# A change to a kernel

A Trainium2 kernel in Tile for eight cores. Each change is traced through the code before it is run; then its result is given, and at the end why.

## The inputs

From the reference program:

~~~python
kernel_name = 'mk_sandwich_d1_jaxref_r8_26290e'
~~~

The reference program's inputs, by name, type and shape, before any split over the cores:

~~~text
L0_attn_x: bfloat16 [4, 1024, 256]
L0_attn_Wq: bfloat16 [2048, 256]
L0_attn_Wk: bfloat16 [512, 256]
L0_attn_Wv: bfloat16 [512, 256]
L0_attn_Wo: bfloat16 [256, 2048]
L0_ffn_gate_w: bfloat16 [256, 64]
L0_ffn_bias: bfloat16 [64]
L0_ffn_w_gate: bfloat16 [64, 256, 96]
L0_ffn_w_up: bfloat16 [64, 256, 96]
L0_ffn_w_down: bfloat16 [64, 96, 256]
L0_ffn_ws_gate: bfloat16 [256, 96]
L0_ffn_ws_up: bfloat16 [256, 96]
L0_ffn_ws_down: bfloat16 [96, 256]
~~~

## The kernel

This version passes the check below. Parts that the changes do not touch are left out, as marked.

~~~python
import math
import random
import numpy as np
import concourse.bass as bass
from concourse import mybir
from concourse.masks import make_identity
BF = mybir.dt.bfloat16
HF = mybir.dt.float16
I32 = mybir.dt.int32
F32 = mybir.dt.float32
ALU = mybir.AluOpType
ACT = mybir.ActivationFunctionType
G8 = [list(range(8))]
C8 = ("core_a", "core_b", "hbm")
# ... lines 15 to 27 stand in the diff
        "L0_ffn_w_down": (C8, None, None),
    }
class Sched:
    def __init__(self, start):
        self.F = {}
# ... lines 33 to 36 left out
        self.cols = {}
        self.end = 0
# ... lines 39 to 43 left out
    def add(self, prio, gen, kind=None):
        st = [prio, gen, None, self.now, 0, OFFS.get(kind, 0) if kind else 0]
        self._next(st, None)
        self.streams.append(st)
    def _next(self, st, val):
        try:
            st[2] = st[1].send(val)
            st[4] = st[5] + self.rng.random() * NOISE
        except StopIteration:
            st[2] = None
    def _ready(self, st):
        choices, deps, key, opt = st[2]
# ... lines 56 to 61 left out
        for name, rk in opt.get("acq", ()):
# ... lines 63 to 79 left out
        for eng, dur in choices:
            s0 = max(t, self.free.get(eng, 0))
            if eng == "PE" and self.cols.get(int(s0) // TICK - 1, 0) < HOT:
                dur = dur * 1.625
            if best is None or s0 + dur < best[0]:
                best = (s0 + dur, s0, eng, choice)
        return best
    def run(self):
        while True:
# ... lines 89 to 92 left out
            for st in self.streams:
                r = self._ready(st)
                if r is None:
                    continue
                sc = (r[1] + st[4], st[0])
                if best is None or sc < best[0]:
                    best = (sc, st, r)
            assert best is not None, [s[2] for s in self.streams]
            _, st, (end, s0, eng, choice) = best
# ... lines 102 to 108 stand in the diff
                    self.cols[k] = self.cols.get(k, 0) + FILL * 1.95
                    n += 1
                if n:
                    self.filler(n)
                    self.free["PE"] = f
                    if f > s0:
                        end += f - s0
                        s0 = f
            choices, deps, key, opt = st[2]
            self.free[eng] = end
            if "issue" in opt:
                self.free[eng] = s0 + opt["issue"]
            if eng == "PE":
                k = int(end) // TICK
                self.cols[k] = self.cols.get(k, 0) + choices[0][1] * 1.95
            self.end = max(self.end, end)
            end += OUT[eng]
            st[3] = end
            if key is not None:
                self.F[key] = end
            for name, rk in opt.get("acq", ()):
                self.rings[choice[name]][1].extend(rk)
            self.choice = choice
            self.last = end
            self._next(st, eng)
OFFS = {'E': 30, 'mask': 30, 0: 60}
NOISE, SEED = 0, 0
OUT = {"PE": 190, "ACT": 130, "DVE": 130, "POOL": 0, "SP": 0, "NOP": 0}
TICK, HOT = 3413, 3060
FILL = 131
# ... lines 139 to 146 left out
def kernel(tc, ins, outs):
    nc = tc.nc
    x_in, out = ins["L0_attn_x"], outs[0]
    pid = nc.partition_id()
    import contextlib
    with contextlib.ExitStack() as st:
        const = st.enter_context(tc.sbuf_pool(name="const", bufs=1))
        wk = st.enter_context(tc.sbuf_pool(name="work", bufs=2))
        dpool = st.enter_context(tc.sbuf_pool(name="dpool", bufs=NDST))
        pp = st.enter_context(tc.sbuf_pool(name="pp", bufs=NP))
        sm = st.enter_context(tc.sbuf_pool(name="small", bufs=4))
        psS = st.enter_context(tc.psum_pool(name="psS", bufs=NS))
        psO = st.enter_context(tc.psum_pool(name="psO", bufs=2))
        psM = st.enter_context(tc.psum_pool(name="psM", bufs=NM))
        psF = st.enter_context(tc.psum_pool(name="psF", bufs=1))
        nc.scalar.preload_act_table_set("natural_log_exp_and_others")
        EN = mybir.EngineType
        st.enter_context(tc.manual_schedule(engines={EN.PE, EN.Activation, EN.DVE, EN.SP}))
# ... lines 165 to 179 stand in the diff
        nc.gpsimd.memset(dull[:], 0.0)
        identh = const.tile([128, 128], HF, name="identh")
        make_identity(nc, identh[:])
        perm = wk.tile([128, 4, 64], BF, name="perm", tag="hTb")
        nc.gpsimd.memset(perm[:], 0.0)
# ... lines 185 to 190 stand in the diff
        make_identity(nc, identf[:])
        ones = const.tile([128, 128], BF, name="ones")
        nc.gpsimd.memset(ones[:], 1.0)
        cau = const.tile([128, 2, 128], HF, name="cau")
        nc.gpsimd.memset(cau[:], 1.0)
        nc.gpsimd.affine_select(out=cau[:], in_=cau[:], compare_op=ALU.is_ge, fill=0.0, base=0,
                                pattern=[[0, 2], [1, 128]], channel_multiplier=-1)
        tri = const.tile([128, 128], BF, name="tri")
        nc.gpsimd.affine_select(out=tri[:], in_=ones[:], compare_op=ALU.is_gt, fill=0.0, base=0,
                                pattern=[[1, 128]], channel_multiplier=-1)
# ... lines 201 to 209 stand in the diff
        def allgather(dst, src, stream):
            with tc.collective(replica_groups=G8, shared_outs=[dst], sems=1, stream=stream) as cc:
                (recv,) = cc.sems
                inc = cc.remote_dma_broadcast_einops(dst, src, remote_sem=recv, repeat="R p f -> S p R f")
                cc.wait_inc(recv, inc, acquire=[dst])
        def alltoall(dst, src, stream):
            with tc.collective(replica_groups=G8, shared_outs=[dst], sems=1, stream=stream) as cc:
                (recv,) = cc.sems
                inc = cc.remote_dma_broadcast_einops(dst, src, remote_sem=recv, rearrange="R p S f -> S p R f")
                cc.wait_inc(recv, inc, acquire=[dst])
        def new_sched():
            sch = Sched(0)
            sch.ring("s", NS)
            sch.ring("o", 2)
# ... lines 224 to 230 stand in the diff
            sch.spare["m"] = [("s", ("E", 79)), ("o", ("os", NB - 1, 7))]
# ... lines 232 to 238 stand in the diff
                opt["acq"] = [(acq, rk)]
            for ring, k in also:
# ... lines 241 to 246 stand in the diff
            return {"m": psM, "s": psS, "o": psO}[r].tile(*a, name=name, tag=r)
        def evac(eng, out_ap, in_ap):
            if eng == "ACT":
                nc.scalar.copy(out_ap, in_ap)
            else:
                nc.vector.tensor_copy(out_ap, in_ap)
        def ln_stats(src, deps=None):
            stt = sm.tile([128, 6], F32, name="stt", tag="stt")
            yield op("DVE", 335, deps)
# ... lines 256 to 262 left out
            rs = sm.tile([128, 1], F32, name="rs", tag="rs")
            yield op("ACT", 94)
            nc.scalar.activation(out=rs[:], in_=ve[:], func=ACT.Exp, scale=-0.5)
            return mv, rs
        def sigmoid(alloc, src, dur, ring):
            yield op("ACT", dur, None, also=[ring])
            t = alloc()
            nc.scalar.activation(out=t[:], in_=src, func=ACT.Exp, scale=-1.0)
            yield op("ACT", dur)
            nc.scalar.activation(out=t[:], in_=t[:], func=ACT.Ln, bias=1.0)
            yield op("ACT", dur)
# ... lines 274 to 279 left out
        rdall = const.tile([128, 16 * NB], F32, name="rdall")
        redo = const.tile([1, 1], I32, name="redo")
        def reducescatter(dst, src, stream):
            with tc.collective(replica_groups=G8, shared_outs=[dst], shared_ins=[src], sems=1, stream=stream) as cc:
                (recv,) = cc.sems
# ... lines 285 to 292 stand in the diff
            yield op("DVE", 260)
            nc.vector.tensor_scalar(out=hx[:], in0=xt[:, b, :], scalar1=m[:, 0:1], scalar2=r[:], op0=ALU.subtract, op1=ALU.mult)
            yield op("PE", 210, acq="m", rk=[("hm", b)])
# ... lines 296 to 311 stand in the diff
        wsu = const.tile([128, 2, 96], BF, name="wsu")
        wsd = const.tile([96, 256], BF, name="wsd")
        wg = const.tile([128, 8, 2, 96], BF, name="wg")
        wu = const.tile([128, 8, 2, 96], BF, name="wu")
        wd = const.tile([96, 8, 256], BF, name="wd")
        woT = const.tile([128, 16, 2, 128], BF, name="woT")
        gw32 = const.tile([128, 2, 64], F32, name="gw32")
# ... lines 319 to 335 stand in the diff
                    c, h = k // 2, k % 2
# ... lines 337 to 371 stand in the diff
            nc.sync.dma_start(out=wsu[:], in_=ins["L0_ffn_ws_up"][:, :].rearrange("(a p) f -> p a f", p=128))
            nc.sync.dma_start(out=wsd[:], in_=ins["L0_ffn_ws_down"][:, :])
            for k, f in enumerate((
                    lambda: nc.sync.dma_start(out=wg[:].rearrange("p e a f -> p (e a) f"),
                                              in_=ins["L0_ffn_w_gate"][:, :, :].rearrange("e (a p) f -> p (e a) f", p=128)),
                    lambda: nc.sync.dma_start(out=wu[:].rearrange("p e a f -> p (e a) f"),
                                              in_=ins["L0_ffn_w_up"][:, :, :].rearrange("e (a p) f -> p (e a) f", p=128)),
                    lambda: nc.sync.dma_start(out=wd[:], in_=ins["L0_ffn_w_down"][:, :, :].rearrange("e f h -> f e h")))):
                yield op("SP", 2000, [("rope", 0, 1)] if k == 0 else [("PV", 4 * k)], issue=60)
                f()
        qks = {}
        swap_by_dma = [False]
# ... lines 384 to 429 stand in the diff
        sps = {}
        osends = {}
# ... lines 432 to 441 stand in the diff
            for u, (b, c, kb) in enumerate(units):
                lo = 1 if kb == 2 * c + 1 else 0
                yield op("ACT", 478 if lo == 0 else 264, [("S", u)] + ([("PV", u - NP)] if u >= NP else []), key=("E", u))
                P = Ps[u] = pp.tile([128, 2, 2, 128], HF, name="P", tag="P")
                s_ps = sps.pop(u)
                nc.scalar.activation(out=P[:, lo:2].rearrange("p a b t -> p (a b t)"),
                                     in_=s_ps[:, lo:2].rearrange("p a b t -> p (a b t)"), func=ACT.Exp, scale=SCL)
        def g_mask():
            for u, (b, c, kb) in enumerate(units):
                if kb >= 2 * c:
                    z = kb - 2 * c
                    yield op("DVE", 202, [("E", u)], key=("M", u))
                    nc.vector.tensor_tensor(out=Ps[u][:, z], in0=Ps[u][:, z], in1=cau[:], op=ALU.mult)
# ... lines 455 to 463 stand in the diff
                else:
                    yield op("PE", 66 * 2 * n, dep, key=("PV", u))
                P = Ps.pop(u)
                for s in range(2 - n, 2):
# ... lines 468 to 474 stand in the diff
                for i in range(8):
                    c, s = i // 2, i % 2
                    u = 20 * b + c * (c + 1) + 2 * c + s
                    rd = rdall[:, 16 * b + 2 * i:16 * b + 2 * i + 2]
                    yield op("DVE", 77, [("PV", u)], also=[("osend", ("or", b))] if i == 0 else ())
                    if i == 0:
                        osends[b] = wk.tile([128, 8, 256], HF, name="osend", tag="osend")
# ... lines 482 to 484 left out
                    if e == "DVE":
                        nc.vector.tensor_tensor(out=osends[b][:, i, :].rearrange("p (h d) -> p h d", h=2),
                                                in0=o[:, :, 0:128], in1=rd.unsqueeze(2).to_broadcast([128, 2, 128]),
                                                op=ALU.mult)
# ... lines 489 to 493 left out
        def g_shared(b, o):
            yield op("PE", 270, [("hTb", b)], key=("gum", b), acq="m", rk=[("gu", b)])
            gu = psm([96, 2, 128], F32, name="sgu")
# ... lines 497 to 499 left out
            th = yield from sigmoid(lambda: wk.tile([96, 128], F32, name="sth", tag="sth"), gu[:, 0, :], 158, ("sth", ("gu", b)))
# ... lines 501 to 508 left out
        def g_chain(b, group):
# ... lines 510 to 514 left out
            for half in range(2):
                yield op("PE", 530, [("or", b)], key=("oTm", b) if half else None, acq="m", rk=[("oT", b, half)])
                ps = psm([128, 8, 128], HF, name="oTp")
                for k in range(8):
                    hd = half * 8 + k
                    nc.tensor.transpose(ps[:, k, :], of[:, hd * 128:(hd + 1) * 128], identh[:])
                e = yield op(("DVE", "ACT"), (600, 900), key=("oT", b, half), also=() if half else [("oT", ("at2", b))])
                if half == 0:
                    oT = wk.tile([128, 16, 128], HF, name="oT", tag="oT", bufs=1)
                evac(e, oT[:, half * 8:half * 8 + 8, :], ps[:])
            at = None
            for half in range(2):
                if half == 0:
                    yield op("PE", 1050, [("oT", b, 0), ("woT", 3)], acq="m", rk=[("at", b)])
                    at = psm([128, 256], F32, name="at")
                else:
                    yield op("PE", 1050, [("oT", b, 1)], key=("at2", b))
                for hd in range(half * 8, half * 8 + 8):
                    nc.tensor.matmul(at[:], lhsT=oT[:, hd, :], rhs=woT[:, hd].rearrange("p c d -> p (c d)"),
                                     start=(hd == 0), stop=(hd == 15))
            m, r = yield from ln_stats(at[:])
            F["m", b] = sch.end
            yield op("DVE", 452, None, key=("at", b), also=[("xs", ("x1", b))])
            xs = wk.tile([128, 256], F32, name="xs", tag="xs")
            nc.vector.scalar_tensor_tensor(out=xs[:], in0=at[:], scalar=r[:], in1=xt[:, b, :], op0=ALU.mult, op1=ALU.add)
            mr = sm.tile([128, 1], F32, name="mr", tag="mr")
            yield op("DVE", 70, [("m", b)])
            nc.vector.tensor_tensor(out=mr[:], in0=m[:, 0:1], in1=r[:], op=ALU.mult)
            m2, r2 = yield from ln_stats(xs[:], [("at", b)])
# ... lines 544 to 550 stand in the diff
            e = yield op(("ACT", "DVE"), (264, 331), also=[("hT32", ("lg", b))])
            hT32 = wk.tile([128, 2, 128], F32, name="hT32", tag="hT32")
            evac(e, hT32[:], ps[:])
            e = yield op(("DVE", "ACT"), (331, 264), key=("hTb", b), also=[("hTb", ("gum", b))])
# ... lines 555 to 561 stand in the diff
            yield op("ACT", 104, None, key=("ex", b), also=[("rt", ("w", b))])
            ex = sm.tile([128, 64], F32, name="ex", tag="ex", bufs=2)
            nc.scalar.activation(out=ex[:], in_=lg[:], func=ACT.Exp, scale=-1.0)
            yield op("ACT", 307, [("h", b)], key=("msgc", b), also=[("msg", ("A", b))])
            msg = wk.tile([128, 320], BF, name="msg", tag="msg")
            nc.scalar.copy(msg[:, 0:256], h32[:])
            yield op("DVE", 102, [("ex", b)])
            nc.vector.tensor_scalar(out=ex[:], in0=ex[:], scalar1=1.0, scalar2=1e30, op0=ALU.add, op1=ALU.min)
            sc = sm.tile([128, 64], F32, name="sc", tag="sc", bufs=2)
            yield op("DVE", 469)
            nc.vector.reciprocal(sc[:], ex[:])
            sb = sm.tile([128, 64], F32, name="sb", tag="sb", bufs=2)
            yield op("DVE", 135)
            nc.vector.tensor_tensor(out=sb[:], in0=sc[:], in1=bias32[:], op=ALU.add)
            mx = sm.tile([128, 8, 8], F32, name="mx", tag="mx", bufs=2)
# ... lines 577 to 581 left out
            nc.vector.tensor_tensor(out=gs[:], in0=mx[:, :, 0], in1=mx[:, :, 1], op=ALU.add)
# ... lines 583 to 606 left out
            A = wk.tile([128, 8, 320], BF, name="A", tag="A")
            allgather(A[:], msg[:], stream=f"a{b}")
            yield op("DVE", 323, [("h", b)], key=("x1", b))
            o.x1 = wk.tile([128, 256], F32, name="x1", tag="x1", bufs=4)
# ... lines 611 to 624 left out
            key = sm.tile([128, 8, 8], BF, name="key", tag="key")
# ... lines 626 to 629 left out
            OH = wk.tile([128, 8, 48, 8], BF, name="OH", tag=sch.choice["OH"])
# ... lines 631 to 686 left out
            for bb in group:
                yield from g_combine(bb, gid, EO)
                sch.add(PRIO_C, g_finish(bb), bb)
        def g_combine(b, gid, EO):
            o = rests[b]
            for jj in range(4):
                yield op("PE", 786, [("EO", gid, q) for q in range(3)] + [("OT", b, q) for q in range(3)], key=(("ypL", b) if jj == 3 else None), acq="m", rk=[("ys", b, jj)])
                ps = psm([128, 2, 256], F32, name="yp")
                for k in range(2):
                    for q in range(3):
                        nc.tensor.matmul(ps[:, k, :], lhsT=o.OT[:, q, 2 * jj + k, :], rhs=EO[:, q, :], start=(q == 0), stop=(q == 2))
                e = yield op(("ACT", "DVE"), (478, 600), key=("ys", b, jj), also=() if jj else [("ys", ("yr", b))])
                if jj == 0:
                    ys = wk.tile([128, 8, 256], BF, name="ys", tag="ys")
                evac(e, ys[:, 2 * jj:2 * jj + 2, :], ps[:])
            o.ys = ys
        def g_finish(b):
            o = rests[b]
            end = b == NB - 1
            if end:
                yield op("POOL", 2700, [("ys", b, jj) for jj in range(4)], key=("yr", b), issue=100, also=[("d", ("fp", b))])
                yr = dpool.tile([128, 8, 256], BF, name="yr8", tag="d")
                alltoall(yr[:], o.ys[:], stream=f"y{b}")
            else:
                yield op("POOL", RSNS, [("ys", b, jj) for jj in range(4)], key=("yr", b), issue=100, also=[("yr", ("fp", b))])
# ... lines 712 to 718 stand in the diff
                nc.tensor.matmul(ps[:], lhsT=ident[:], rhs=yr[:, k], start=False, stop=(k == parts - 1))
            m, r = yield from ln_stats(ps[:])
            yield op("DVE", 452, None, key=("yn", b), also=[("yn", ("end", b))])
            yn = wk.tile([128, 256], F32, name="yn", tag="yn", bufs=1)
            nc.vector.tensor_scalar(out=yn[:], in0=ps[:], scalar1=m[:, 0:1], scalar2=r[:], op0=ALU.subtract, op1=ALU.mult)
            yield op("DVE", 335, None, key=("end", b), also=[("x2", ("fin", b))])
            x2 = wk.tile([128, 256], BF, name="x2", tag="x2")
            nc.vector.tensor_tensor(out=x2[:], in0=yn[:], in1=o.x1[:], op=ALU.add)
            fin = None
            for k in range(2 if end else 1):
                pr = slice(64 * k, 64 * k + 64) if end else slice(0, 128)
                yield op("POOL", 2300, [("end", b)], key=("fin", b) if k or not end else ("fin0", b), issue=100,
                         also=() if k else [("d", ("out", b))])
                if k == 0:
                    fin = dpool.tile([128, 8, 256], BF, name="fin", tag="d")
                allgather(fin[pr], x2[pr], stream=f"f{b}{k}")
            for k in range(2 if end else 1):
                pr = slice(64 * k, 64 * k + 64) if end else slice(0, 128)
                yield op("SP", 3000, [("fin", b) if k or not end else ("fin0", b)], key=("out", b) if k or not end else None, issue=400)
                nc.sync.dma_start(out=out[b, :, :].rearrange("(r p) f -> p r f", p=128)[pr], in_=fin[pr])
        def g_ot(b, o, OH, W8):
            OHW = None
            for q in range(2):
                yield op("DVE", 835, [("OH", b)], key=("OHW", b, q), also=() if q else [("OHW", ("OTm", b))])
                if q == 0:
                    OHW = wk.tile([128, 8, 48, 8], BF, name="OHW", tag="OHW", bufs=1)
# ... lines 745 to 747 left out
            for q in range(3):
# ... lines 749 to 753 left out
                if q == 0:
                    o.OT = wk.tile([128, 3, 8, 128], BF, name="OT", tag=sch.choice["OT"])
                evac(e, o.OT[:, q], ps[:])
            yield op("NOP", 0, [("bTm", b)], key=("OHr", b))
        def g_guard():
            t1 = sm.tile([128, 16 * NB], F32, name="gd1", tag="gd1", bufs=1)
            yield op("DVE", 130, [("os", NB - 1, 7)])
            nc.vector.tensor_scalar(out=t1[:], in0=rdall[:], scalar1=1e-9, scalar2=None, op0=ALU.is_gt)
            cnt = sm.tile([128, 1], F32, name="gcnt", tag="gcnt", bufs=1)
            yield op("DVE", 200)
            nc.vector.scalar_tensor_tensor(out=t1[:], in0=rdall[:], scalar=RD_MAX, in1=t1[:], op0=ALU.is_le, op1=ALU.mult,
                                           accum_out=cnt[:])
            bad = sm.tile([128, 1], BF, name="gbad", tag="gbad", bufs=1)
            yield op("DVE", 70)
            nc.vector.tensor_scalar(out=bad[:], in0=cnt[:], scalar1=16.0 * NB - 0.5, scalar2=None, op0=ALU.is_lt)
            yield op("PE", 60, None, acq="m", rk=["gbad"])
            ps = psm([128, 16], F32, name="gsum")
            nc.tensor.matmul(ps[:], lhsT=ones[:], rhs=bad[:].to_broadcast([128, 16]), start=True, stop=True)
            gm = sm.tile([128, 16], BF, name="gm", tag="gm", bufs=1)
            yield op("DVE", 100, None, key="gbad")
            nc.vector.tensor_copy(gm[:], ps[:])
            yield op("POOL", 2700, None, issue=100)
            ga = sm.tile([128, 8, 16], BF, name="ga", tag="ga", bufs=1)
            allgather(ga[:], gm[:], stream="guard")
            yield op("DVE", 200)
            gx = sm.tile([1, 1], F32, name="gx", tag="gx", bufs=1)
            nc.vector.tensor_reduce(out=gx[:], in_=ga[0:1].rearrange("p r k -> p (r k)"), op=ALU.max, axis=mybir.AxisListType.X)
            yield op("DVE", 70, None, key="redo")
# ... lines 782 to 797 stand in the diff
                    mx = sm.tile([128, 1], F32, name="smx", tag="gcnt", bufs=1)
                    nc.vector.tensor_reduce(out=mx[:], in_=sx[:, 0:n], op=ALU.max, axis=mybir.AxisListType.X)
                    nm = sm.tile([128, 1], F32, name="snm", tag="gx", bufs=1)
                    nc.vector.tensor_scalar(out=nm[:], in0=mx[:], scalar1=-SCL, scalar2=None, op0=ALU.mult)
                    P = wk.tile([128, 1024], HF, name="Pq", tag="ys")
                    nc.scalar.activation(out=P[:, 0:n], in_=sx[:, 0:n], func=ACT.Exp, scale=SCL, bias=nm[:])
                    ps = psM.tile([128, 8, 128], HF, name="PTp", tag="m")
                    for k in range(i + 1):
                        nc.tensor.transpose(ps[:, k, :], P[:, k * 128:(k + 1) * 128], identh[:])
                    PT = wk.tile([128, 8, 128], HF, name="PT", tag="A")
# ... lines 808 to 814 stand in the diff
                    F["os", b, i] = sch.end
        def after(deps, gen):
            yield op("NOP", 0, deps)
            yield from gen()
        PRIO_C = 10
        GROUPS = [[0, 1], [0, 1], [2], [3]]
        for b in range(NB):
            sch.add(2 * b, g_prep(b))
        sch.add(1, g_weights())
        for b in range(NB):
            sch.add(0, after([("hT", b)] + ([("rope", b - 1, 1)] if b else []) + ([("S", 20 * (b - 1) - 1)] if b >= 2 else []), lambda b=b: g_proj(b)), "proj")
            sch.add(PRIO_C, after([("os", b, 7)], lambda b=b: g_chain(b, GROUPS[b])), b)
        sch.add(7, g_S(), "S")
        sch.add(6, g_E(), "E")
# ... lines 829 to 835 stand in the diff
        sch.free["PE"] = 2700
        sch.run()
        again = nc.values_load(redo[:], skip_runtime_bounds_check_because="used as a branch condition only")
# ... lines 839 to 845 stand in the diff
                F[k] = 0
            swap_by_dma[0] = True
            nc.vector.memset(carry[:], 0.0)
            for b in range(NB):
                for g in (g_prep, g_proj, g_attn_max, lambda b: g_chain(b, [b])):
                    sch.add(1, g(b))
                    sch.run()
~~~

## The check

Each version is built for the chip and then run in the instruction-level simulator with its race detector on. The run must end, and the outputs must be finite and agree with the reference within bounds. A version can fail by a data race, a semaphore race, a deadlock, NaN or inf, wrong values, a read of memory that it has not written, or a refusal by the build. The simulator fills memory that was never written with NaN and refuses most reads of bytes that still belong to an earlier tile. Tile gives a tile its slot at its first write; tiles of one tag take their slots in the order in which the code first writes them, while other ready work may be reordered; a deadlock over slots is found when the kernel is built.

## Change 1, to the kernel above

~~~diff
--- before.py
+++ after.py
@@ -15,13 +15,11 @@
 NB = 4
 EPS = 1e-5
 RD_MAX = 4.0
-NDST, NP, NS, NM = 7, 6, 3, 2
+NDST, NP, NS, NM = 6, 6, 3, 2
 def input_shard_spec():
     return {
         "L0_attn_x": (None, C8, None),
         "L0_attn_Wq": (C8, None),
-        "L0_attn_Wk": (("core_a", "core_b"), None),
-        "L0_attn_Wv": (("core_a", "core_b"), None),
         "L0_attn_Wo": (None, C8),
         "L0_ffn_w_gate": (C8, None, None),
         "L0_ffn_w_up": (C8, None, None),
@@ -102,7 +100,8 @@
             if eng == "PE" and self.filler is not None:
                 f = self.free.get("PE", 0)
                 n = 0
-                while f + FILL <= s0 - 30 and self.cols.get(int(f) // TICK, 0) < HOT + 300:
+                lead = st[2][3].get("hot")
+                while f + FILL <= s0 - (lead or 30) and (lead or self.cols.get(int(f) // TICK, 0) < HOT + 300):
                     hot = self.cols.get(int(f) // TICK - 1, 0) >= HOT
                     f += FILL if hot else FILL * 1.625
                     k = int(f) // TICK
@@ -165,15 +164,15 @@
         xt = const.tile([128, NB, 256], BF, name="xt")
         nc.sync.dma_start(out=xt[:, 0, :], in_=x_in[0, :, :])
         wq = wk.tile([128, 2, 256], BF, name="wq", tag="x1", bufs=4)
-        wkk = wk.tile([128, 256], BF, name="wkk", tag="x2")
-        wv = wk.tile([128, 256], BF, name="wv", tag="x2")
-        nc.scalar.dma_start(out=wkk[:], in_=ins["L0_attn_Wk"][:, :])
+        wkk = wk.tile([128, 4, 256], BF, name="wkk", tag="OH")
+        wv = wk.tile([128, 4, 256], BF, name="wv", tag="OH")
+        nc.scalar.dma_start(out=wkk[:], in_=ins["L0_attn_Wk"][:, :].rearrange("(h d) c -> d h c", h=4))
         nc.sync.dma_start(out=wq[:], in_=ins["L0_attn_Wq"][:, :].rearrange("(h d) c -> d h c", h=2))
-        nc.sync.dma_start(out=wv[:], in_=ins["L0_attn_Wv"][:, :])
-        nc.sync.dma_start(out=xt[:, 1:4, :], in_=x_in[1:4, :, :].rearrange("b p f -> p b f"))
+        nc.sync.dma_start(out=wv[:], in_=ins["L0_attn_Wv"][:, :].rearrange("(h d) c -> d h c", h=4))
         tab = const.tile([128, 2, 1024], HF, name="tab")
         tabd = nc.inline_tensor(_rope_tables().astype(np.float16))
         nc.sync.dma_start(out=tab[:], in_=tabd[:, :, :])
+        nc.sync.dma_start(out=xt[:, 1:4, :], in_=x_in[1:4, :, :].rearrange("b p f -> p b f"))
         epst = const.tile([128, 1], F32, name="epst")
         nc.gpsimd.memset(epst[:], EPS)
         dull = const.tile([128, 256], BF, name="dull")
@@ -185,6 +184,9 @@
         for k, par in enumerate((0, 1, 1, 0)):
             nc.gpsimd.affine_select(out=perm[:, k, :], in_=perm[:, k, :], compare_op=ALU.not_equal, fill=1.0, base=-par,
                                     pattern=[[-2, 64]], channel_multiplier=1)
+        swapm = const.tile([128, 128], HF, name="swapm")
+        nc.gpsimd.tensor_copy(swapm[:, 0:64], identh[:, 64:128])
+        nc.gpsimd.tensor_copy(swapm[:, 64:128], identh[:, 0:64])
         ident = const.tile([128, 128], BF, name="ident")
         make_identity(nc, ident[:])
         identf = const.tile([128, 128], F32, name="identf")
@@ -201,9 +203,9 @@
         iota = const.tile([128, 48, 8], BF, name="iota")
         nc.gpsimd.iota(iota[:], pattern=[[1, 48], [0, 8]], base=-64, channel_multiplier=0,
                        allow_small_or_imprecise_dtypes=True)
-        V1 = [const.tile([128, 8, 129], HF, name=f"V1_{i}") for i in range(2)]
-        for i in range(2):
-            nc.gpsimd.memset(V1[i][:, :, 128:129], 1.0)
+        KV = [const.tile([128, 8, 257], HF, name=f"KV{i}") for i in range(NB)]
+        for i in range(NB):
+            nc.gpsimd.memset(KV[i][:, :, 256:257], 1.0)
         hmms = [const.tile([96, 8, 384], BF, name=f"hmm{i}") for i in range(1)]
         carry = const.tile([128, 8], BF, name="carry")
         nc.gpsimd.memset(carry[:], 0.0)
@@ -224,7 +226,7 @@
             sch.ring("m", NM)
             for name, n in (("d", NDST), ("osend", 2), ("oT", 1), ("xs", 2), ("h32", 2), ("hT32", 2), ("hTb", 2), ("msg", 2),
                             ("A", 2), ("OH", 2), ("bT", 2), ("es", 2), ("hmm", 1), ("EO", 2), ("OT", 2), ("ys", 2),
-                            ("yn", 1), ("OHW", 1), ("yr", 2), ("x2", 2), ("sth", 2), ("rt", 2), ("qk", 2), ("rs", 2)):
+                            ("yn", 1), ("OHW", 1), ("yr", 2), ("x2", 2), ("sth", 2), ("rt", 2), ("qk", 2), ("rs", 2), ("kr", 2), ("ks", 1)):
                 sch.ring(name, n)
             sch.spare["OH"] = [("qk", ("S", 79))]
             sch.spare["OT"] = [("rs", ("rope", NB - 1, 1))]
@@ -232,7 +234,7 @@
             return sch
         sch = new_sched()
         F = sch.F
-        def op(eng, dur, deps=None, key=None, acq=None, rk=(), issue=None, also=()):
+        def op(eng, dur, deps=None, key=None, acq=None, rk=(), issue=None, also=(), hot=None):
             ch = [(eng, dur)] if isinstance(eng, str) else list(zip(eng, dur))
             opt = {}
             if acq:
@@ -241,6 +243,8 @@
                 opt.setdefault("acq", []).append((ring, [k]))
             if issue is not None:
                 opt["issue"] = issue
+            if hot:
+                opt["hot"] = hot
             return ch, deps, key, opt
         def psm(*a, name):
             r = sch.choice["m"]
@@ -285,8 +289,9 @@
                 inc = cc.remote_dma_broadcast_einops(dst, src, remote_sem=recv, reduce="R p S f -> S p f", op=ALU.add)
                 cc.wait_inc(recv, inc, acquire=[dst], acquire_for_writing=[src])
         hT = [None] * NB
-        F["x0"], F["x1"], F["tab"], F["w"], F["wqd"], F["wlate"] = 2300, 5500, 6000, 4700, 4700, 24000
+        F["x0"], F["x1"], F["tab"], F["w"], F["wqd"], F["wvd"] = 2300, 7000, 6500, 4900, 4900, 5500
         TP = 66
+        hms = [None] * NB
         def g_prep(b):
             m, r = yield from ln_stats(xt[:, b, :], ["x0" if b == 0 else "x1"])
             hx = wk.tile([128, 256], HF, name="hx", tag="hx")
@@ -296,16 +301,16 @@
             ps = psm([128, 2, 128], HF, name="hxp")
             for c in range(2):
                 nc.tensor.transpose(ps[:, c, :], hx[:, c * 128:(c + 1) * 128], identh[:])
-            hm_ = wk.tile([128, 256], HF, name="hTm", tag="hTm", bufs=4)
+            hm_ = hms[b] = wk.tile([128, 256], HF, name="hTm", tag="hTm", bufs=4)
             yield op("DVE", 200, key=("hm", b))
             nc.vector.tensor_copy(hm_[:], ps[:].rearrange("p c t -> p (c t)"))
-            yield op("POOL", 2900, key=("hT", b), issue=100, also=[("d", ("V", b, 1))])
+            yield op("POOL", 2900, key=("hT", b), issue=100, also=[("d", ("qp", b))])
             t = dpool.tile([128, 8, 256], HF, name=f"hT{b}", tag="d")
             allgather(t[:], hm_[:], stream=f"h{b}")
             hT[b] = t
         wqT = const.tile([128, 2, 2, 128], BF, name="wqT")
-        wkT = const.tile([128, 2, 128], BF, name="wkT")
-        wvT = const.tile([128, 2, 128], BF, name="wvT")
+        wkvT = wk.tile([128, 2, 2, 4, 128], BF, name="wkvT", tag="A")
+        wkT, wvT = wkvT[:, 0], wkvT[:, 1]
         gw = const.tile([128, 2, 64], BF, name="gw")
         biasb = const.tile([128, 64], BF, name="biasb")
         wsg = const.tile([128, 2, 96], BF, name="wsg")
@@ -319,17 +324,26 @@
         bias32 = const.tile([128, 64], F32, name="bias32")
         SCL = 1.0 / math.sqrt(128.0)
         wqS = wk.tile([128, 2, 2, 128], BF, name="wqS", tag="xs")
-        wkS = wk.tile([128, 2, 128], BF, name="wkS", tag="hTb")
         permN = perm[:, 0:2, :].rearrange("p a d -> p (a d)")
         permS = perm[:, 2:4, :].rearrange("p a d -> p (a d)")
         def g_weights():
+            for c in range(2):
+                yield op("PE", 264, ["w"], acq="s", rk=[("wk_", c)])
+                ps = psS.tile([128, 4, 128], F32, name="wtp", tag="s")
+                for k in range(4):
+                    nc.tensor.matmul(ps[:, k, :], lhsT=wkk[:, k, c * 128:(c + 1) * 128], rhs=permN, start=True, stop=True)
+                e = yield op(("ACT", "DVE"), (478, 600), key=("wk_", c))
+                evac(e, wkT[:, c].rearrange("p h d -> p (h d)"), ps[:].rearrange("p c d -> p (c d)"))
+            F["wk"] = max(F["wk_", 0], F["wk_", 1])
+            sch.add(1, g_weights_q())
+            yield op("PE", 530, ["wvd"], acq="s", rk=["wev"])
+            ps = psS.tile([128, 8, 128], BF, name="wvp", tag="s")
+            for k in range(8):
+                nc.tensor.transpose(ps[:, k, :], wv[:, k % 4, (k // 4) * 128:(k // 4 + 1) * 128], ident[:])
+            e = yield op(("DVE", "ACT"), (600, 900), key="wev")
+            evac(e, wvT.rearrange("p c h d -> p (c h d)"), ps[:].rearrange("p c d -> p (c d)"))
+        def g_weights_q():
             for sw_, pm in ((0, permN), (1, permS)):
-                yield op("PE", 264, ["w"], acq="s", rk=[("wk_", sw_)])
-                ps = psS.tile([128, 2, 128], F32, name="wtp", tag="s")
-                for c in range(2):
-                    nc.tensor.matmul(ps[:, c, :], lhsT=wkk[:, c * 128:(c + 1) * 128], rhs=pm, start=True, stop=True)
-                e = yield op(("ACT", "DVE"), (264, 335), key=("wk_", sw_))
-                evac(e, (wkS if sw_ else wkT)[:].rearrange("p c d -> p (c d)"), ps[:].rearrange("p c d -> p (c d)"))
                 yield op("PE", 264, ["wqd"], acq="s", rk=[("wq_", sw_)])
                 ps = psS.tile([128, 4, 128], F32, name="wtp", tag="s")
                 for k in range(4):
@@ -337,35 +351,63 @@
                     nc.tensor.matmul(ps[:, k, :], lhsT=wq[:, h, c * 128:(c + 1) * 128], rhs=pm, start=True, stop=True)
                 e = yield op(("ACT", "DVE"), (478, 600), key=("wq_", sw_))
                 evac(e, (wqS if sw_ else wqT)[:].rearrange("p c h d -> p (c h d)"), ps[:].rearrange("p c d -> p (c d)"))
-            F["wk"], F["wq"], F["wqs"] = F["wk_", 0], F["wq_", 0], F["wq_", 1]
-            yield op("PE", 264, ["wqd"], acq="s", rk=["wev"])
-            ps = psS.tile([128, 2, 128], BF, name="wvp", tag="s")
+                if not sw_:
+                    F["wq"] = F["wq_", 0]
+            F["wqs"] = F["wq_", 1]
+        def g_kv(b):
+            hm = hms[b]
+            yield op("PE", 530, [("hm", b), "wk"], acq="s", rk=[("kr", b)])
+            ps = psS.tile([128, 4, 128], F32, name="kp", tag="s")
+            for k in range(4):
+                for c in range(2):
+                    nc.tensor.matmul(ps[:, k, :], lhsT=wkT[:, c, k, :], rhs=hm[:, c * 128:(c + 1) * 128], start=(c == 0), stop=(c == 1))
+            e = yield op(("ACT", "DVE"), (478, 600), key=("kr", b), also=[("kr", ("kk", b))])
+            kr = wk.tile([128, 4, 128], HF, name="kr", tag="kr")
+            evac(e, kr[:], ps[:])
+            yield op("PE", 264, acq="s", rk=[("ks", b)])
+            ps = psS.tile([128, 4, 128], F32, name="ksp", tag="s")
+            nc.tensor.matmul(ps[:], lhsT=swapm[:], rhs=kr[:], start=True, stop=True)
+            yield op("DVE", 600, None, key=("ks", b), also=[("ks", ("kk", b))])
+            cosb, sinb = (tab[:, i, bass.ds(pid * 128, 128)].unsqueeze(1).to_broadcast([128, 4, 128]) for i in range(2))
+            ks = wk.tile([128, 4, 128], HF, name="ks", tag="ks", bufs=1)
+            nc.vector.tensor_tensor(out=ks[:], in0=ps[:], in1=sinb, op=ALU.mult)
+            yield op("DVE", 340, [("kr", b), "tab"])
+            nc.vector.tensor_tensor(out=kr[:], in0=kr[:], in1=cosb, op=ALU.mult)
+            yield op("DVE", 620, None, key=("kk", b), also=[("ys", ("KV", b))])
+            kvs = wk.tile([128, 4, 2, 256], HF, name="kvs", tag="ys")
+            nc.vector.tensor_tensor(out=kvs[:, :, :, 0:128], in0=kr[:].unsqueeze(2).to_broadcast([128, 4, 2, 128]),
+                                    in1=ks[:].unsqueeze(2).to_broadcast([128, 4, 2, 128]), op=ALU.add)
+            yield op("PE", 530, [("hm", b), "wev"], acq="s", rk=[("vs", b)])
+            ps = psS.tile([128, 4, 128], F32, name="vp", tag="s")
             for c in range(2):
-                nc.tensor.transpose(ps[:, c, :], wv[:, c * 128:(c + 1) * 128], ident[:])
-            e = yield op(("ACT", "DVE"), (264, 335), key="wev")
-            evac(e, wvT[:].rearrange("p c d -> p (c d)"), ps[:].rearrange("p c d -> p (c d)"))
+                nc.tensor.matmul(ps[:], lhsT=hm[:, c * 128:(c + 1) * 128], rhs=wvT[:, c].rearrange("p h d -> p (h d)"), start=(c == 0), stop=(c == 1))
+            e = yield op(("ACT", "DVE"), (900, 1130), key=("vs", b))
+            evac(e, kvs[:, :, :, 128:256], ps[:].unsqueeze(2).to_broadcast([128, 4, 2, 128]))
+            yield op("POOL", 2900, [("kk", b), ("vs", b)], key=("KV", b), issue=100)
+            alltoall(KV[b][:, :, 0:256], kvs[:].rearrange("p h e f -> p (h e) f"), stream=f"kv{b}")
+        def g_late():
+            yield op("DVE", 130, ["wlate"])
+            nc.vector.tensor_copy(gw32[:], gw[:])
+            yield op("DVE", 130, key="gw32")
+            nc.vector.tensor_copy(bias32[:], biasb[:])
         def g_wo():
             yield op("PE", 264, ["wo"], acq="s", rk=["woS"])
             ps = psS.tile([128, 4, 128], BF, name="wop", tag="s")
             for k in range(4):
                 nc.tensor.transpose(ps[:, k, :], wo[0][:, k % 2, (k // 2) * 128:(k // 2 + 1) * 128], ident[:])
             e = yield op(("ACT", "DVE"), (478, 335), key="woS")
-            woS = wk.tile([128, 512], BF, name="woS", tag="ys")
+            woS = wk.tile([128, 512], BF, name="woS", tag="OT")
             evac(e, woS[:], ps[:].rearrange("p k d -> p (k d)"))
             yield op("POOL", 4300, key=("woT", 3), issue=100)
             allgather(woT[:].rearrange("p (r h) c d -> p r (h c d)", h=2), woS[:], stream="wo")
-            yield op("DVE", 130, ["wlate"])
-            nc.vector.tensor_copy(gw32[:], gw[:])
-            yield op("DVE", 130, key="gw32")
-            nc.vector.tensor_copy(bias32[:], biasb[:])
         wo = []
         def g_loads():
             yield op("SP", 3000, [("hT", 3), ("PV", 1)], key="wo", issue=600)
-            wo.append(wk.tile([128, 2, 256], BF, name="wo", tag="ys"))
+            wo.append(wk.tile([128, 2, 256], BF, name="wo", tag="OT"))
             nc.vector.tensor_copy(wo[0][0:1, 0, 0:2], hT[3][0:1, 0, 0:2])
             nc.sync.dma_start(out=wo[0][:], in_=ins["L0_attn_Wo"][:, :].rearrange("(a p) f -> p a f", p=128))
             nc.gpsimd.memset(hmms[0][:], 0.0)
-            yield op("SP", 2000, None, issue=1500)
+            yield op("SP", 4500, None, key="wlate", issue=1500)
             nc.sync.dma_start(out=gw[:], in_=ins["L0_ffn_gate_w"][:, :].rearrange("(a p) f -> p a f", p=128))
             nc.sync.dma_start(out=biasb[:], in_=ins["L0_ffn_bias"][:].unsqueeze(0).to_broadcast([128, 64]))
             nc.sync.dma_start(out=wsg[:], in_=ins["L0_ffn_ws_gate"][:, :].rearrange("(a p) f -> p a f", p=128))
@@ -384,46 +426,34 @@
         def g_proj(b):
             qk = None
             h = hT[b][:].rearrange("p r (c t) -> p r c t", c=2)
-            v1 = V1[b % 2]
-            base = [("PV", 20 * (b - 1) - 1)] if b >= 2 else []
             for t in range(2):
                 ts = slice(t * 512, (t + 1) * 512)
-                for g in range(6 if b == 0 and not swap_by_dma[0] else 3):
-                    hh = (2, 0, 1)[g % 3]
-                    wk_, wq_ = (wkT, wqT) if g < 3 else (wkS, wqS)
-                    yield op("PE", 526, [("hT", b), "wq" if g < 3 else "wqs"] + ([("rope", b - 1, t)] if b else []), acq="s", rk=[("raw", b, t, g)])
+                for g in range(4 if b == 0 and not swap_by_dma[0] else 2):
+                    hh, w_ = g % 2, wqT if g < 2 else wqS
+                    yield op("PE", 526, [("hT", b), "wq" if g < 2 else "wqs"] + ([("rope", b - 1, t)] if b else []), key=("qp", b) if t and g == 1 else None, acq="s", rk=[("raw", b, t, g)])
                     ps = psS.tile([128, 512], F32, name="prj", tag="s")
                     for c in range(2):
-                        lhsT = wk_[:, c, :] if hh == 2 else wq_[:, c, hh, :]
-                        nc.tensor.matmul(ps[:], lhsT=lhsT, rhs=h[:, 4 * t:4 * t + 4, c, :], start=(c == 0), stop=(c == 1))
+                        nc.tensor.matmul(ps[:], lhsT=w_[:, c, hh, :], rhs=h[:, 4 * t:4 * t + 4, c, :], start=(c == 0), stop=(c == 1))
                     e = yield op(("ACT", "DVE"), (478, 700), key=("raw", b, t, g), also=[("rs", ("rope", b, t))] if g == 0 else ())
                     if g == 0:
-                        rs_ = wk.tile([128, 2, 3, 512], HF, name="rs", tag="rs")
+                        rs_ = wk.tile([128, 2, 2, 512], HF, name="rs", tag="rs")
                         raw, sw = rs_[:, 0], rs_[:, 1]
-                    evac(e, (raw if g < 3 else sw)[:, hh, :], ps[:])
+                    evac(e, (raw if g < 2 else sw)[:, hh, :], ps[:])
                 if b or swap_by_dma[0]:
                     yield op("SP", 3000, key=("sw", b, t), issue=500)
                     nc.sync.dma_start(out=sw[0:64, :, :], in_=raw[64:128, :, :])
                     nc.sync.dma_start(out=sw[64:128, :, :], in_=raw[0:64, :, :])
                 else:
-                    F["sw", b, t] = max(F["raw", b, t, g] for g in range(3, 6))
-                cosb = tab[:, 0, ts].unsqueeze(1).to_broadcast([128, 3, 512])
-                sinb = tab[:, 1, ts].unsqueeze(1).to_broadcast([128, 3, 512])
-                yield op("DVE", 870, [("raw", b, t, g) for g in range(3)] + ["tab"] + base, key=("mc", b, t), also=() if t else [("qk", ("S", 20 * b + 19))])
+                    F["sw", b, t] = max(F["raw", b, t, g] for g in range(2, 4))
+                cosb = tab[:, 0, ts].unsqueeze(1).to_broadcast([128, 2, 512])
+                sinb = tab[:, 1, ts].unsqueeze(1).to_broadcast([128, 2, 512])
+                yield op("DVE", 605, [("raw", b, t, g) for g in range(2)] + ["tab"], key=("mc", b, t), also=() if t else [("qk", ("S", 20 * b + 19))])
                 if t == 0:
-                    qk = qks[b] = wk.tile([128, 3, 1024], HF, name="qk", tag="qk")
+                    qk = qks[b] = wk.tile([128, 2, 1024], HF, name="qk", tag="qk")
                 nc.vector.tensor_tensor(out=qk[:, :, ts], in0=raw, in1=cosb, op=ALU.mult)
-                yield op("PE", 530, [("hT", b), "wev"] + base, acq="s", rk=[("V", b, t)])
-                ps = psS.tile([128, 4, 128], F32, name="prv", tag="s")
-                for r in range(4):
-                    for c in range(2):
-                        nc.tensor.matmul(ps[:, r, :], lhsT=h[:, 4 * t + r, c, :], rhs=wvT[:, c, :],
-                                         start=(c == 0), stop=(c == 1))
-                e = yield op(("ACT", "DVE"), (478, 700), key=("V", b, t))
-                evac(e, v1[:, 4 * t:4 * t + 4, 0:128], ps[:])
-                yield op("DVE", 870, [("sw", b, t)])
+                yield op("DVE", 605, [("sw", b, t)])
                 nc.vector.tensor_tensor(out=sw, in0=sw, in1=sinb, op=ALU.mult)
-                yield op("DVE", 870, None, key=("rope", b, t))
+                yield op("DVE", 605, None, key=("rope", b, t))
                 nc.vector.tensor_tensor(out=qk[:, :, ts], in0=qk[:, :, ts], in1=sw, op=ALU.add)
         units = [(b, c, kb) for b in range(NB) for c in range(4) for kb in range(2 * c + 2)]
         Ps = {}
@@ -432,10 +462,10 @@
         def g_S():
             for u, (b, c, kb) in enumerate(units):
                 n = 1 if kb == 2 * c + 1 else 2
-                yield op("PE", 131 * n, [("rope", b, c // 2)], key=("S", u), acq="s", rk=[("E", u)])
+                yield op("PE", 131 * n, [("rope", b, c // 2), ("KV", b)], key=("S", u), acq="s", rk=[("E", u)])
                 q4 = qks[b][:, 0:2, :].rearrange("p h (c s t) -> p c s h t", s=2, t=128)
                 s_ps = sps[u] = psS.tile([128, 2, 2, 128], F32, name="s", tag="s")
-                kT = qks[b][:, 2, kb * 128:(kb + 1) * 128]
+                kT = KV[b][:, kb, 0:128]
                 for s in range(2 - n, 2):
                     nc.tensor.matmul(s_ps[:, s], lhsT=kT, rhs=q4[:, c, s], start=True, stop=True)
         def g_E():
@@ -455,9 +485,8 @@
         ops_ = {}
         def g_PV():
             for u, (b, c, kb) in enumerate(units):
-                v1 = V1[b % 2]
                 n = 1 if kb == 2 * c + 1 else 2
-                dep = [("M", u) if kb >= 2 * c else ("E", u), ("V", b, kb // 4)]
+                dep = [("M", u) if kb >= 2 * c else ("E", u)]
                 if kb == 0:
                     yield op("PE", 66 * 2 * n, dep, key=("PV", u), acq="o", rk=[("os", b, 2 * c), ("os", b, 2 * c + 1)])
                     ops_[b, c] = [psO.tile([128, 2, 129], F32, name="o", tag="o") for _ in range(2)]
@@ -468,7 +497,7 @@
                     o = ops_[b, c][s]
                     last = kb == 2 * c + s
                     for h in range(2):
-                        nc.tensor.matmul(o[:, h, :], lhsT=P[:, s, h, :], rhs=v1[:, kb, :],
+                        nc.tensor.matmul(o[:, h, :], lhsT=P[:, s, h, :], rhs=KV[b][:, kb, 128:257],
                                          start=(kb == 0 and h == 0), stop=(last and h == 1), skip_group_check=True)
         def g_norm():
             for b in range(NB):
@@ -544,7 +573,7 @@
             yield op("DVE", 323, None, key=("h", b), also=[("h32", ("msgc", b))])
             h32 = wk.tile([128, 256], F32, name="h32", tag="h32")
             nc.vector.tensor_scalar(out=h32[:], in0=xs[:], scalar1=m2[:, 0:1], scalar2=r2[:], op0=ALU.subtract, op1=ALU.mult)
-            yield op("PE", 420, None, acq="m", rk=[("hTb", b)])
+            yield op("PE", 262, None, acq="m", rk=[("hTb", b)])
             ps = psm([128, 2, 128], F32, name="hTp")
             for c in range(2):
                 nc.tensor.transpose(ps[:, c, :], h32[:, c * 128:(c + 1) * 128], identf[:])
@@ -555,7 +584,7 @@
             o.hTb = wk.tile([128, 2, 128], BF, name="hTb", tag="hTb")
             evac(e, o.hTb[:], ps[:])
             sch.add(PRIO_C, g_shared(b, o), b)
-            yield op("PE", 430, None, key=("lg", b), acq="m", rk=[("ex", b)])
+            yield op("PE", 264, None, key=("lg", b), acq="m", rk=[("ex", b)])
             lg = psm([128, 64], F32, name="lg")
             for c in range(2):
                 nc.tensor.matmul(lg[:], lhsT=hT32[:, c, :], rhs=gw32[:, c, :], start=(c == 0), stop=(c == 1))
@@ -712,7 +741,7 @@
                 yr = wk.tile([128, 1, 256], BF, name="yr", tag="yr")
                 reducescatter(yr[:, 0], o.ys[:], stream=f"y{b}")
             parts = 8 if end else 1
-            yield op("PE", 131 * (1 + parts), [("yr", b), ("gu", b)], key=("fp", b), acq="m", rk=[("yn", b)])
+            yield op("PE", 131 * (1 + parts), [("yr", b), ("gu", b)], key=("fp", b), acq="m", rk=[("yn", b)], hot=400 if end else None)
             ps = psm([128, 256], F32, name="fp")
             nc.tensor.matmul(ps[:], lhsT=o.hs[:], rhs=wsd[:], start=True, stop=False)
             for k in range(parts):
@@ -782,16 +811,16 @@
             nc.vector.tensor_scalar(out=redo[:], in0=gx[:], scalar1=0.5, scalar2=None, op0=ALU.is_gt)
         def g_attn_max(b):
             osend = osends[b] = wk.tile([128, 8, 256], HF, name="osend", tag="osend")
-            qk, v1 = qks[b], V1[b % 2]
+            qk, kv = qks[b], KV[b]
             for h in range(2):
                 for i in range(8):
                     n = (i + 1) * 128
-                    yield op("PE", 500, [("rope", b, 0), ("rope", b, 1), ("V", b, 0), ("V", b, 1)])
+                    yield op("PE", 500, [("rope", b, 0), ("rope", b, 1), ("KV", b)])
                     sx = wk.tile([128, 1024], F32, name="sx", tag="oT", bufs=1)
                     for k0 in range(0, n, 512):
                         w = min(512, n - k0)
                         ps = psS.tile([128, 512], F32, name="sq", tag="s")
-                        nc.tensor.matmul(ps[:, 0:w], lhsT=qk[:, h, i * 128:(i + 1) * 128], rhs=qk[:, 2, k0:k0 + w], start=True, stop=True)
+                        nc.tensor.matmul(ps[:, 0:w], lhsT=qk[:, h, i * 128:(i + 1) * 128], rhs=kv[:, k0 // 128:(k0 + w) // 128, 0:128], start=True, stop=True)
                         nc.vector.tensor_copy(sx[:, k0:k0 + w], ps[:, 0:w])
                     nc.gpsimd.affine_select(out=sx[:, n - 128:n], in_=sx[:, n - 128:n], compare_op=ALU.is_ge, fill=-1e30, base=0,
                                             pattern=[[-1, 128]], channel_multiplier=1)
@@ -808,7 +837,7 @@
                     nc.vector.tensor_copy(PT[:, 0:i + 1, :], ps[:, 0:i + 1, :])
                     o = psO.tile([128, 129], F32, name="oq", tag="o")
                     for k in range(i + 1):
-                        nc.tensor.matmul(o[:], lhsT=PT[:, k, :], rhs=v1[:, k, :], start=(k == 0), stop=(k == i))
+                        nc.tensor.matmul(o[:], lhsT=PT[:, k, :], rhs=kv[:, k, 128:257], start=(k == 0), stop=(k == i))
                     rd = rdall[:, 0:1]
                     nc.vector.reciprocal(rd, o[:, 128:129])
                     nc.vector.tensor_scalar(out=osend[:, i, h * 128:(h + 1) * 128], in0=o[:, 0:128], scalar1=rd, scalar2=None, op0=ALU.mult)
@@ -829,7 +858,10 @@
         sch.add(5, g_mask(), "mask")
         sch.add(6, g_PV(), "PV")
         sch.add(5, g_norm(), "norm")
+        for b in range(NB):
+            sch.add(3 + b, after([("hm", b)], lambda b=b: g_kv(b)), "kv")
         sch.add(20, g_wo())
+        sch.add(20, g_late())
         sch.add(12, g_loads())
         sch.add(9, g_guard())
         sch.filler = fill
@@ -839,7 +871,7 @@
         with tc.If(again, preferred_fallthrough_block=False):
             sch = new_sched()
             F = sch.F
-            seeds = ["x0", "x1", "tab", "wq", "wqs", "wev", "gw32", ("woT", 3)]
+            seeds = [("KV", b) for b in range(NB)] + ["x0", "x1", "tab", "wq", "wqs", "gw32", ("woT", 3)]
             for u in range(len(units)):
                 seeds += [("S", u), ("E", u), ("PV", u)]
             for k in seeds:
~~~

### Trace

1. The hunks in order.
   - Constants: `NDST` 7 to 6. Wk and Wv lose their shard entries, so each core holds 512 rows.
   - `Sched.run`: a `lead` taken from `opt["hot"]` for the filler loop.
   - Loads: `wkk`, `wv` become [128,4,256] under tag "OH"; the `xt[:,1:4]` DMA moves after `tab`.
   - `swapm` [128,128] HF is new. `V1` (two tiles) becomes `KV` (four of [128,8,257] HF).
   - Rings "kr" 2 and "ks" 1 are new; `op` takes `hot`; `F["wvd"]` is new and the constant "wlate" goes.
   - `g_prep`: `hms[b]`; ring "d" is released by ("qp",b).
   - `wkT`, `wvT` become views of `wkvT`, tag "A"; `wkS` goes.
   - `g_weights` is split; `g_kv` and `g_late` are new; `wo`, `woS` move from "ys" to "OT".
   - `g_proj` handles only two q heads; `g_S`, `g_PV`, `g_attn_max` read `KV`.
   - Durations, stream additions and redo seeds follow.

2. Weight shapes. `wkk` is `"(h d) c -> d h c"` with h=4: 4·256·2 = 2048 B, while OH needs 8·48·8·2 = 6144 B. The two tiles fill the two OH slots. Their last readers are in `g_weights`, long before OH(0). The K loop forms, for c=0 and c=1, four products `lhsT=wkk[:, k, c*128:...]` by `permN`, filling 4·128·4 = 2048 B, one bank. Every product is one complete group, so later `start=True` clears do no harm. V uses eight BF transposes, 8·128·2 = 2048 B; k=5 is head 1, c=1, and the destination order is `c h d`, so index 5 matches.

3. Is `wkvT` safe in tag "A"? Its size is 2·2·4·128·2 = 4096 B against 8·320·2 = 5120 B for A. With two slots, A(0) takes the other slot and A(1) needs `wkvT` or A(0) released; with `g_kv(3)` emitted before A(1), `wkvT` can be released by then. `g_kv(3)` needs hm(3), "wk", "wev" and rings that empty as each earlier KV goes out; none of these needs a chain. A(1) is behind os(1,7), well into attention, and the scheduler picks by earliest start. Block 3's prep precedes that by a wide margin. No cycle appears.

4. `g_kv` keys and slots. Ring "kr" frees on ("kk",b), "ks" on ("kk",b), "ys" on ("KV",b). For b=0 and 1 the two ys slots go to kvs0 and kvs1; kvs2 waits on KV 0, kvs3 on KV 1. Ring s: ("kr",b), ("ks",b), ("vs",b) are all set by the evacuating op. `sch.add` inside `g_weights` happens in `_next`, outside the loop over `self.streams`. `F["wk"]` is set after both evacuations are emitted.
   kvs holds 4·2·256·2 = 4096 B, the size of `ys` [128,8,256] BF. Both its halves are written before the send: f 0:128 by the add and 128:256 by `evac`.

5. RoPE arithmetic. `swapm[:, 0:64]` is `identh[:, 64:128]`, so column j<64 has its 1 at row j+64; `swapm.T @ kr` exchanges halves. `permN` is [even, odd] and `permS` [odd, even], so the exchange equals the old `permS` projection. The swap matmul reads raw `kr` in code order before `kr *= cosb`; Tile tracks that write after read. Its output is 512 fp32 columns, exactly one bank by the Trainium skill's PSUM page.
   The table slice `bass.ds(pid * 128, 128)` reaches at most 896+128 = 1024. Tokens arrive in rank order through allgather, so rank r's slice starts at 128r. Rank equal to `pid` fits G8 = 0..7.

6. Are the operands legal? The ks multiply has one PSUM input (`ps`) and one SBUF input; the Trainium skill's PSUM page allows one. The kvs add has both inputs in SBUF at partition 0, with free dims 4,2,128: three, which fits three 3-D patterns if the partition is counted apart; the SBUF page gives a 4-D layout for an operand. The `swapm` copies are GpSimd on SBUF only. Mixed BF weights with HF activations already occur in `g_proj`'s matmul, and `rhs` with three dims against a 2-D output occurs there too.

7. All-to-all indices. `"p h e f -> p (h e) f"` gives destination S=2h+e. Core S holds q heads 2S and 2S+1; 16 q heads over 4 KV heads give KV head S//2 = h. The old Wk sharding over core_a, core_b gave four shards of 128 rows, consistent. KV[b][:, R, 0:128] is K transposed for token block R, read as `kT`; [.., 128:257] is V plus the ones column set by memset at 256. The transfer writes 0:256 and so leaves 256 alone. Rows are 514 B, aligned to the element size.

8. Remote writes: KV[b] is written once per run and has its own const storage per b, so no peer overwrites a block still being read. `acquire=[dst]` orders the wait with the reads in `g_S` and `g_PV`. PV lost its V dependency, but E follows S, which has ("KV", b), and Tile tracks the real bytes.

9. `g_proj`: ("qp",0) is set at t=1, g=1, while g=2,3 still read hT0. Does the d slot come back early? In the main pass the d tag sees hT0..3, `orecv` four times and fin or yr8 five times: thirteen tiles on six slots. Tile number 7 comes long after those reads are emitted, and the release follows real accessors. `rs` and `qk` shrink to 4096 B, but spare OT and OH at 6144 B keep the slot sizes; a tag is sized to its largest tile.

10. `wo`/`woS` in OT: OT(0) follows a chain that needs ("woT",3), so both are read out by then. `g_late` reads `gw` after key "wlate", which `g_loads` sets together with the DMA. No op waits on "gw32", though it remains a seed.

11. Redo path. `new_sched` has empty F; seeds supply ("KV",b), "wq", "wqs", "gw32". `g_proj` sets ("qp",b) and rope; "wev" and "V" no longer have readers. KV is still intact there, and `kv[:, k0 // 128:(k0 + w) // 128, 0:128]` covers w columns: for n=640, 512 then 128.

12. Space. KV adds 16448−4128 B, `swapm` 256, kr and ks 3072; `wkT`/`wvT` give back 1024 and dpool 4096: about +10.5 KB. The total depends on tiles in left-out lines and cannot be formed; the `NDST` cut returns a 4 KB slot.

13. The filler loop with lead=400 is bounded by `f + FILL <= s0 - lead`; it only adds dummy work.

14. No fault stands. The riskiest access is the kvs all-to-all into KV read by `g_S`; `cc.wait_inc(recv, inc, acquire=[dst])` closes it, with the index match of step 7. The remaining doubts are SBUF space and the register-offset read of `tab`. The forecast is a pass.

Verdict before the run: it passes the check (chance of passing: 80 in 100).

### Result

The version passed the check.

## Why change 1 passed

A near version read memory that it had not written, or went out of bounds:

~~~text
concourse.bass_interp.WorkerFailure: Worker process crashed during simulation: 1 (exit code 1), 2 (exit code 1), 3 (exit code 1), 4 (exit code 1), 5 (exit code 1), 7 (exit code 1), 8 (exit code 1)
Worker 1 raised RuntimeError: Attempt to read data for sbuf tensor gw_204 (id: 32) accessed memory that's uninitialized
(The other workers' errors are in this exception's `raised`, and on stderr.)
~~~

From that version to this one:

~~~diff
--- before.py
+++ after.py
@@ -290,5 +290,5 @@
                 cc.wait_inc(recv, inc, acquire=[dst], acquire_for_writing=[src])
         hT = [None] * NB
-        F["x0"], F["x1"], F["tab"], F["w"], F["wqd"], F["wvd"], F["wlate"] = 2300, 7000, 6500, 4900, 4900, 5500, 24000
+        F["x0"], F["x1"], F["tab"], F["w"], F["wqd"], F["wvd"] = 2300, 7000, 6500, 4900, 4900, 5500
         TP = 66
         hms = [None] * NB
@@ -408,5 +408,5 @@
             nc.sync.dma_start(out=wo[0][:], in_=ins["L0_attn_Wo"][:, :].rearrange("(a p) f -> p a f", p=128))
             nc.gpsimd.memset(hmms[0][:], 0.0)
-            yield op("SP", 2000, None, issue=1500)
+            yield op("SP", 4500, None, key="wlate", issue=1500)
             nc.sync.dma_start(out=gw[:], in_=ins["L0_ffn_gate_w"][:, :].rearrange("(a p) f -> p a f", p=128))
             nc.sync.dma_start(out=biasb[:], in_=ins["L0_ffn_bias"][:].unsqueeze(0).to_broadcast([128, 64]))
~~~

The place most easily broken is the new `g_late`. It reads `gw` and `biasb` into `gw32` and `bias32`, and their DMAs are issued by another stream, `g_loads`. Nothing but a scheduler key puts the two in the right emission order.

In the near version `F["wlate"]` was preset to 24000 and the `g_loads` op carried no key. `["wlate"]` was therefore met as soon as modelled time got there, whether or not the DMA had been emitted. Tile draws a dependency from a read only to accesses already traced, so a copy emitted first has no writer to wait for. The message names `gw_204` as uninitialized, which fits `nc.vector.tensor_copy(gw32[:], gw[:])` emitted before `nc.sync.dma_start(out=gw[:], ...)`.

Here the preset is gone and `yield op("SP", 4500, None, key="wlate", issue=1500)` sets the key. When that op is chosen, `_next` resumes the generator, which emits the DMAs at once, before another stream is picked. `g_late` can be chosen only later, so its copies see the writes and Tile adds the semaphore.

In the kernel before the change the same two copies stood at the end of `g_wo`, behind `["wo"]` and the `woS` ops as well as the preset. The deciding rule comes from the code and Tile's tracing; the message confirms the buffer.

On a chip. No chip run of this version is shown, and a pass in the simulator leaves that open.

The trace in hindsight. Step 10 decided it: key "wlate" is set "together with the DMA". It did not note that the constant's removal is what makes the wait real.

Step 9 counts rightly: four hT tiles, four `orecv`, four `fin` (one per b) and one `yr8` make thirteen in the main pass, and number 7, the third after hT3, is the first that needs a slot back; it is ordered by ("qp",b) and the tracked reads.

Step 12 left the space total open; the pass settles that it fits. Steps 3 and 9 argued slot order partly from timing, and the pass settles that the build found no cycle. As step 10 says, no op waits on "gw32"; the `lg` op that reads the tile has deps None.

To carry over. When a copy moves to its own scheduled stream, check that the key it waits for is set by the op that emits the writing DMA, not preset to a time.
